# A change to a kernel

A Trainium2 kernel in raw Bass. Each change is traced through the code before it is run; then its result is given, and at the end why.

## The inputs

From the reference program:

~~~python
kernel_name = 'mk_lm_tower_d1_tok_ids1024_r4_bd1f98'
~~~

The reference program's inputs, by name, type and shape:

~~~text
x: int32 [32, 128]
L0_tok_emb0: float32 [5000, 256]
L0_tok_emb1: float32 [5000, 64]
L0_tok_emb2: float32 [40000, 16]
L0_tok_emb3: float32 [217735, 4]
L0_tok_proj0: float32 [256, 256]
L0_tok_proj1: float32 [256, 64]
L0_tok_proj2: float32 [256, 16]
L0_tok_proj3: float32 [256, 4]
L0_attn_W_kqv: float32 [256, 768]
L0_attn_b_kqv: float32 [768]
L0_attn_W_proj: float32 [256, 256]
L0_attn_b_proj: float32 [256]
L0_attn_slopes: float32 [16]
L0_ffn_gate_weight: float32 [32, 256]
L0_ffn_gate_up_proj: float32 [32, 384, 256]
L0_ffn_down_proj: float32 [32, 256, 192]
~~~

## The kernel

This version passes the check below. Parts that the changes do not touch are left out, as marked.

~~~python
import concourse.bass as bass
from concourse import mybir
from contextlib import ExitStack
def kernel_body(
    nc: bass.Bass,
    tokens: bass.AP,
    emb0: bass.AP,
    emb1: bass.AP,
    emb2: bass.AP,
    emb3: bass.AP,
    proj0: bass.AP,
    proj1: bass.AP,
    proj2: bass.AP,
    proj3: bass.AP,
    w_kqv: bass.AP,
    b_kqv: bass.AP,
    w_proj: bass.AP,
    b_proj: bass.AP,
    slopes: bass.AP,
    gate_weight: bass.AP,
    gate_up_proj: bass.AP,
    down_proj: bass.AP,
    out: bass.AP,
):
    fp32, bf16, i32 = mybir.dt.float32, mybir.dt.bfloat16, mybir.dt.int32
    ALU = mybir.AluOpType
    ACT = mybir.ActivationFunctionType
    AX = mybir.AxisListType
    P = 128
    NB, S = tokens.shape
    DM = emb0.shape[1]
    KC = DM // P
    NTOK = NB * S
    EMBS = [emb0, emb1, emb2, emb3]
    PROJS = [proj0, proj1, proj2, proj3]
    WIDTHS = [e.shape[1] for e in EMBS]
    STARTS = [sum(WIDTHS[:n]) for n in range(4)]
    FIRST_ID = [sum(e.shape[0] for e in EMBS[:n]) for n in range(4)]
    EW = sum(WIDTHS)
    ER = EW - KC * P
    H = slopes.shape[0]
    D = DM // H
    NC = 4
    HC = H // NC
    PAIRS = P // (2 * D)
    NE, F2, _ = gate_up_proj.shape
    F = F2 // 2
    F1 = F - P
    CAP = 256
    CC = CAP // P
    XW = DM + NE
    NEG = 1e30
    BIG = float(1 << 24)
    EPS = 1e-5
    QSCALE = -float(D) ** -0.5
    def head_of(c, j):
        return (j // 2) * 2 * PAIRS + 2 * c + j % 2
    xrow = nc.dram_tensor("xrow", (NTOK + CAP, XW), fp32).ap()
    counts_dram = nc.dram_tensor("counts_dram", (NB, NE, S), bf16).ap()
    ctx = ExitStack()
    with ctx:
        def sb(name, shape, dt=fp32):
            return ctx.enter_context(nc.sbuf_tensor(name, shape, dt))
        def pb(name, shape, dt=fp32):
            return ctx.enter_context(nc.psum_tensor(name, shape, dt))
        def sem(name):
            return ctx.enter_context(nc.semaphore(name))
# ... lines 68 to 97 left out
        vbias = sb("vbias", [P, DM])
        pbias = sb("pbias", [P, DM])
        wkqv = sb("wkqv", [P, KC, 3 * DM])
        wq = sb("wq", [P, KC, DM])
# ... lines 102 to 105 left out
        embT = sb("embT", [P, 2, (KC + 1) * P])
        h_all = sb("h_all", [P, NB, DM])
        hb = sb("hb", [P, 2, DM])
        st1 = sb("st1", [P, 2, 6])
        mv1 = sb("mv1", [P, 2, 2])
# ... lines 111 to 150 left out
        before = sb("before", [NB, 2, CAP])
# ... lines 152 to 172 left out
        bank = [pb(f"bank{n}", [P, 512]) for n in range(8)]
# ... lines 174 to 204 left out
        embT_done = sem("embT_done")
        embT_copied = sem("embT_copied")
        h_done = sem("h_done")
        h_copied = sem("h_copied")
        st1_done = sem("st1_done")
        mv1_done = sem("mv1_done")
        var1_ready = sem("var1_ready")
        rs1_ready = sem("rs1_ready")
        hb_ready = sem("hb_ready")
        ln1_ready = sem("ln1_ready")
        ln1T_done = sem("ln1T_done")
# ... lines 216 to 231 left out
        proj_done = sem("proj_done")
        h1_ready = sem("h1_ready")
        st2_done = sem("st2_done")
        mv2_done = sem("mv2_done")
# ... lines 236 to 255 left out
        cnt_out = [sem(f"cnt_out{n}") for n in range(2)]
        cum_in = sem("cum_in")
        cum_clear = sem("cum_clear")
        p1_left = sem("p1_left")
        before_ready = sem("before_ready")
        onehot_ready = sem("onehot_ready")
        rows_done = sem("rows_done")
        count_ready = sem("count_ready")
        row_a = sem("row_a")
        row_b = sem("row_b")
        row_c = sem("row_c")
        rows_ready = sem("rows_ready")
        gidx_copied = sem("gidx_copied")
        sidx_copied = sem("sidx_copied")
        xg_in = [sem(f"xg_in{n}") for n in range(2)]
        gu_in = [sem(f"gu_in{n}") for n in range(2)]
        dn_in = [sem(f"dn_in{n}") for n in range(2)]
        guT_done = sem("guT_done")
        dnT_done = sem("dnT_done")
        wT_copied_act = sem("wT_copied_act")
        wT_copied_dve = sem("wT_copied_dve")
        xgT_done = sem("xgT_done")
        xgT_copied = sem("xgT_copied")
        wcol_ready = sem("wcol_ready")
        gate_done = sem("gate_done")
        silu_ready = sem("silu_ready")
        hT_ready = sem("hT_ready")
        eo_done = sem("eo_done")
        eo_ready = sem("eo_ready")
        added = [sem(f"added{n}") for n in range(2)]
        block = ctx.enter_context(nc.Block())
        AHEAD, BEHIND = 3, 3
        FULL_LO, FULL_HI = BEHIND + 1, NB - AHEAD - 1
        def steps(eng, step):
            for i in range(-AHEAD, FULL_LO):
                step(i, i % 2, lambda lag, i=i: 0 <= i + lag < NB)
            with eng.Fori(FULL_LO // 2, FULL_HI // 2) as t:
                for par in range(2):
                    step(2 * t + par, par, lambda lag: True)
            for i in range(FULL_HI, NB + BEHIND):
                step(i, i % 2, lambda lag, i=i: 0 <= i + lag < NB)
        def known(v):
            return isinstance(v, int)
        def wait(eng, s, v):
            if not known(v) or v > 0:
                eng.wait_ge(s, v)
        @block.sync
        def _(sp):
            sp.dma_start(ids_rows[:], tokens).then_inc(ids_in, 16)
            for n in range(4):
                sp.dma_start(proj_rows[:, :, STARTS[n]:STARTS[n] + WIDTHS[n]],
                             PROJS[n].rearrange("(c p) d -> p c d", p=P)).then_inc(small_in, 16)
            sp.dma_start(gate_rows[:], gate_weight).then_inc(small_in, 16)
            sp.dma_start(bias_rows[:], b_kqv.rearrange("(c p) -> c p", p=P)).then_inc(small_in, 16)
            sp.dma_start(slopes_b[:], slopes.partition_broadcast(P)).then_inc(small_in, 16)
            sp.dma_start(wkqv[:], w_kqv.rearrange("(c p) n -> p c n", p=P)).then_inc(weights_in, 16)
            sp.dma_start(wproj[:], w_proj.rearrange("(c p) n -> p c n", p=P)).then_inc(weights_in, 16)
            sp.dma_start(vbias[:], b_kqv[2 * DM:3 * DM].partition_broadcast(P)).then_inc(weights_in, 16)
            sp.dma_start(pbias[:], b_proj.partition_broadcast(P)).then_inc(weights_in, 16)
            sp.wait_ge(zeros_ready, 1)
            sp.dma_start(xrow[NTOK:NTOK + CAP, :].rearrange("(c p) w -> p c w", p=P), zeros[:]).then_inc(spare_out, 16)
            sp.dma_start(out[NTOK:NTOK + CAP, :].rearrange("(c p) w -> p c w", p=P),
                         zeros[:, :, 0:DM]).then_inc(spare_out, 16)
            def step(i, par, has):
                if has(-1):
                    b, p = i - 1, 1 - par
                    wait(sp, h1_ready, b + 1)
                    sp.dma_start(out[bass.ds(b * S, S), :], h1[:, p, :]).then_inc(h1_out[p], 16)
                if has(-2):
                    b, p = i - 2, par
                    wait(sp, row_ready, b + 1)
                    sp.dma_start(xrow[bass.ds(b * S, S), :], xr[:, p, :]).then_inc(row_out[p], 16)
                if has(-3):
                    b, p = i - 3, 1 - par
                    wait(sp, cnt_copied, b + 1)
                    sp.dma_start(counts_dram[bass.ds(b, 1), :, :].rearrange("b e s -> e (b s)"),
                                 cnt[:, p, :]).then_inc(cnt_out[p], 16)
            steps(sp, step)
            for n in range(2):
                sp.wait_ge(cnt_out[n], 16 * NB // 2)
            sp.dma_start(cum[:], counts_dram).then_inc(cum_in, 16)
            sp.wait_ge(cum_clear, 1)
            sp.dma_start(cum_p[1:NB, :, :], counts_dram[0:NB - 1, :, :]).then_inc(cum_in, 16)
            def load(e, p, t):
                if not (known(e) and e < 2):
                    wait(sp, guT_done, e - 1)
                    wait(sp, dnT_done, e - 1)
                rows = gate_up_proj[bass.ds(e, 1), :, :].rearrange("e (a f) h -> f (e a) h", a=2)
                sp.dma_start(gu[:, p, 0:3:2, :], rows[0:P, :, :]).then_inc(gu_in[p], 16)
                for a in range(2):
                    sp.dma_start(gu[a * F1:(a + 1) * F1, p, 1, :], rows[P:F, a, :]).then_inc(gu_in[p], 16)
                sp.dma_start(dn[:, p, :, :], down_proj[bass.ds(e, 1), :, :].rearrange("e (c p) f -> p (e c) f", p=P)
                             ).then_inc(dn_in[p], 16)
            load(0, 0, 0)
            load(1, 1, 0)
            with sp.Fori(1, NE // 2) as t:
                for p in range(2):
                    load(2 * t + p, p, t)
            for n in range(2):
                sp.wait_ge(added[n], 16 * CC * NE // 2)
        @block.gpsimd
        def _(pool):
            nc.gpsimd.memset(ident[:], 0.0).then_inc(pool_step, 1)
            nc.gpsimd.memset(upper_f[:], 1.0).then_inc(pool_step, 1)
            nc.gpsimd.memset(minus_half[:], -0.5)
            nc.gpsimd.iota(rel_i[:], pattern=[[1, S]], base=0, channel_multiplier=-1)
            nc.gpsimd.iota(part_i[:], pattern=[[0, 1]], base=0, channel_multiplier=1)
            nc.gpsimd.iota(slot_i[:], pattern=[[1, CAP]], base=0, channel_multiplier=0)
            nc.gpsimd.iota(seq_i[:], pattern=[[0, 1]], base=0, channel_multiplier=P)
            nc.gpsimd.iota(slotp_i[:], pattern=[[P, CC]], base=0, channel_multiplier=1)
            pool.wait_ge(pool_step, 2)
            nc.gpsimd.affine_select(out=ident[:], in_=ident[:], compare_op=ALU.not_equal, fill=1.0, base=0,
                                    pattern=[[-1, P]], channel_multiplier=1)
            nc.gpsimd.affine_select(out=upper_f[:], in_=upper_f[:], compare_op=ALU.is_ge, fill=0.0, base=0,
                                    pattern=[[1, P]], channel_multiplier=-1).then_inc(pool_const, 1)
            def prepare_gather(b, p, t):
                wait(pool, embT_done, b - 1)
                wait(pool, gathered[p], 64 * t)
                nc.gpsimd.tensor_copy(idx[:, p, :], ids_all[:, bass.ds(b, 1), :].rearrange("p b n -> p (b n)")
                                      ).then_inc(idx_copied, 1)
                nc.gpsimd.memset(emb[:, p, :], 0.0).then_inc(emb_clear, 1)
                wait(pool, emb_clear, b + 1)
                wait(pool, idx_copied, b + 1)
            def gather(p):
                for n in range(4):
                    nc.gpsimd.indirect_dma_start(
                        out=emb[:, p, STARTS[n]:STARTS[n] + WIDTHS[n]], out_offset=None, in_=EMBS[n],
                        in_offset=bass.IndirectOffsetOnAxis(ap=idx[:, p, n:n + 1], axis=0),
                        bounds_check=EMBS[n].shape[0] - 1, oob_is_err=False).then_inc(gathered[p], 16)
            def step(i, par, has, t):
                if has(-1):
                    b, p = i - 1, 1 - par
                    wait(pool, var2_ready, b + 1)
                    nc.gpsimd.tensor_tensor(rs2[:, p, :], ve2[:, p, :], minus_half[:], ALU.pow).then_inc(rs2_ready, 1)
                if has(2):
                    b, p = i + 2, par
                    wait(pool, var1_ready, b + 1)
                    nc.gpsimd.tensor_tensor(rs1[:, p, :], ve1[:, p, :], minus_half[:], ALU.pow).then_inc(rs1_ready, 1)
                if has(3):
                    prepare_gather(i + 3, 1 - par, t(3))
                if has(0):
                    b, p = i, par
                    wait(pool, h1_ready, b - 1)
                    nc.gpsimd.tensor_tensor(hb[:, p, :], h_all[:, bass.ds(b, 1), :].rearrange("p b n -> p (b n)"),
                                            pbias[:], ALU.add).then_inc(hb_ready, 1)
                if has(3):
                    gather(1 - par)
            pool.wait_ge(ids_ready, 1)
            pool.wait_ge(weights_in, 64)
            for i in range(-AHEAD, FULL_LO):
                step(i, i % 2, lambda lag, i=i: 0 <= i + lag < NB, lambda lag, i=i: (i + lag) // 2)
            with pool.Fori(FULL_LO // 2, FULL_HI // 2) as t:
                for par in range(2):
                    step(2 * t + par, par, lambda lag: True, lambda lag: t + (par + lag) // 2)
            for i in range(FULL_HI, NB + BEHIND):
                step(i, i % 2, lambda lag, i=i: 0 <= i + lag < NB, lambda lag, i=i: (i + lag) // 2)
            pool.wait_ge(spare_out, 32)
            for n in range(2):
                pool.wait_ge(row_out[n], 16 * NB // 2)
                pool.wait_ge(h1_out[n], 16 * NB // 2)
            def fetch(e, p, t):
                wait(pool, rows_ready, e + 1)
                wait(pool, xg_in[p], 16 * CC * t)
                wait(pool, xgT_done, e - 1)
                wait(pool, wcol_ready, e - 1)
                nc.gpsimd.tensor_copy(gidx[:, p, :], rows_all[:, bass.ds(e, 1), :].rearrange("p e c -> p (e c)")
                                      ).then_inc(gidx_copied, 1)
                pool.wait_ge(spare_out, 32)
                wait(pool, gidx_copied, e + 1)
                for c in range(CC):
                    nc.gpsimd.indirect_dma_start(
                        out=xg[:, p, c, :], out_offset=None, in_=xrow,
                        in_offset=bass.IndirectOffsetOnAxis(ap=gidx[:, p, c:c + 1], axis=0),
                        bounds_check=NTOK + CAP - 1, oob_is_err=False).then_inc(xg_in[p], 16)
            def add(e, p, t):
                if known(e) and e == 0:
                    pass
                else:
                    wait(pool, added[1 - p], 16 * CC * (t + p))
                nc.gpsimd.tensor_copy(sidx[:, p, :], rows_all[:, bass.ds(e, 1), :].rearrange("p e c -> p (e c)")
                                      ).then_inc(sidx_copied, 1)
                pool.wait_ge(spare_out, 32)
                wait(pool, eo_ready, e + 1)
                wait(pool, sidx_copied, e + 1)
                for c in range(CC):
                    nc.gpsimd.indirect_dma_start(
                        out=out, out_offset=bass.IndirectOffsetOnAxis(ap=sidx[:, p, c:c + 1], axis=0),
                        in_=eo[:, p, c, :], in_offset=None, bounds_check=NTOK + CAP - 1, oob_is_err=True,
                        compute_op=ALU.add).then_inc(added[p], 16)
            fetch(0, 0, 0)
            fetch(1, 1, 0)
            with pool.Fori(0, NE // 2 - 1) as t:
                for p in range(2):
                    fetch(2 * t + 2 + p, p, t + 1)
                    add(2 * t + p, p, t)
            for p in range(2):
                add(NE - 2 + p, p, NE // 2 - 1)
        @block.scalar
        def _(act):
            def exps(i, p, c):
                wait(act, min_ready, NC * i + c + 1)
                for j in range(HC):
                    last = nc.scalar.activation(sc[:, p, c, j, :], sc[:, p, c, j, :], ACT.Exp,
                                                bias=mn[:, p, c, j:j + 1], scale=-1.0)
                last.then_inc(prob_ready, 1)
            def probT_copy(i, c):
                wait(act, probT_done, NC * i + c + 1)
                wait(act, pv_done, NC * i + c - 1)
                nc.scalar.copy(pT[:, c % 2, :, :], probT_ps[c % 2][:].rearrange("p (j s) -> p j s", j=HC)
                               ).then_inc(probT_copied, 1)
            def step(i, par, has):
                if has(2):
                    b, p = i + 2, par
                    wait(act, embT_done, b + 1)
                    nc.scalar.copy(embT[:, p, 0:KC * P], embT_ps[:, 0:KC * P])
                    nc.scalar.copy(embT[0:ER, p, KC * P:], embT_ps[0:ER, KC * P:(KC + 1) * P]).then_inc(embT_copied, 1)
                if has(0):
                    exps(i, par, 0)
                if has(-1):
                    b, p = i - 1, 1 - par
                    wait(act, yT_done, b + 1)
                    nc.scalar.copy(yT[:, p, :], yT_ps).then_inc(yT_copied, 1)
                if has(2):
                    b = i + 2
                    wait(act, h_done, b + 1)
                    nc.scalar.copy(h_all[:, bass.ds(b, 1), :].rearrange("p b n -> p (b n)"), h_ps).then_inc(h_copied, 1)
                if has(0):
                    exps(i, par, 1)
                    exps(i, par, 2)
                if has(1):
                    b, p = i + 1, 1 - par
                    wait(act, ln1T_done, b + 1)
                    nc.scalar.copy(ln1T[:, p, :], ln1T_ps).then_inc(ln1T_copied, 1)
                if has(0):
                    probT_copy(i, 0)
                    exps(i, par, 3)
                    probT_copy(i, 1)
                if has(-2):
                    b, p = i - 2, par
                    wait(act, ln2T_done, b + 1)
                    nc.scalar.copy(ln2T[:, p, :], ln2T_ps).then_inc(ln2T_copied, 1)
                if has(0):
                    probT_copy(i, 2)
                    probT_copy(i, 3)
                if has(-2):
                    b, p = i - 2, par
                    wait(act, nmax_ready, b + 1)
                    nc.scalar.activation(ex[:, p, :], logits[:, p, :], ACT.Exp, bias=nmax[:, p, :]).then_inc(ex_ready, 1)
            steps(act, step)
            def weights(e, p):
                wait(act, guT_done, e + 1)
                nc.scalar.copy(guT[:, p, 0, :], guT_ps[0][:, 0:F2])
                wait(act, dnT_done, e + 1)
                nc.scalar.copy(dnT[:, p, 0, :], dnT_ps[:, 0:DM])
                nc.scalar.copy(dnT[0:F1, p, 1, :], dnT_ps[0:F1, DM:2 * DM]).then_inc(wT_copied_act, 1)
                wait(act, xgT_done, e + 1)
                nc.scalar.copy(xgT[:, p, :, :], xgT_ps[:].rearrange("p (c s) -> p c s", c=KC)).then_inc(xgT_copied, 1)
            def silus(e):
                wait(act, gate_done, 3 * e + 2)
                wait(act, hT_ready, e)
                nc.scalar.activation(silu_a[:], gate_ps, ACT.Silu)
                nc.scalar.activation(silu_b[:], mixed_ps[0:F1, :], ACT.Silu).then_inc(silu_ready, 1)
            weights(0, 0)
            silus(0)
            with act.Fori(0, NE // 2 - 1) as t:
                for p in range(2):
                    weights(2 * t + 1 + p, 1 - p)
                    silus(2 * t + 1 + p)
            weights(NE - 1, 1)
            silus(NE - 1)
        @block.vector
        def _(dve):
            v = nc.vector
            chain = [0]
            def link(ins):
                chain[0] += 1
                ins.then_inc(dve_step, 1)
                dve.wait_ge(dve_step, chain[0])
# ... lines 534 to 546 left out
            v.tensor_copy(slotp[:], slotp_i[:])
            v.tensor_scalar(spare[:], slotp_i[:], float(NTOK - P), None, ALU.add)
            link(v.tensor_scalar(part_b[:], part_i[:], D, None, ALU.bitwise_and))
            link(v.tensor_scalar(even[:], part_b[:], 0.0, None, ALU.is_equal))
            v.tensor_scalar(odd[:], even[:], -1.0, 1.0, ALU.mult, ALU.add)
            dve.wait_ge(setup_T, 1)
            link(v.tensor_copy(ids_t[:], bank[3][:, 0:NB]))
            for n in range(4):
                v.tensor_scalar(low[:, n, :], ids_t[:], float(FIRST_ID[n]), BIG, ALU.is_lt, ALU.mult)
                last = v.tensor_scalar(shifted[:, n, :], ids_t[:], -float(FIRST_ID[n]), None, ALU.add)
            link(last)
            v.tensor_tensor(ids_all[:].rearrange("p b n -> p n b"), low[:], shifted[:], ALU.add).then_inc(ids_ready, 1)
            dve.wait_ge(setup_T, 2)
            v.tensor_copy(projT[:], bank[0][:].rearrange("p (c n) -> p c n", c=KC))
# ... lines 561 to 575 left out
            for c in range(NC):
                for j in range(HC):
                    last = v.tensor_tensor(bias_neg[:, c, j, :], bias_neg[:, c, j, :], rel[:], ALU.add)
            last.then_inc(setup_ready, 1)
            dve.wait_ge(setup_ready, 1)
            def scores(i, p, c):
                n = NC * i + c
                wait(dve, score_done, n + 1)
                if c == 0:
                    wait(dve, pv_done, NC * (i - 1))
                v.tensor_tensor(sc[:, p, c, :, :], score_ps[c % 2][:].rearrange("p (j s) -> p j s", j=HC),
                                bias_neg[:, c, :, :], ALU.add).then_inc(score_read, 1)
                wait(dve, score_read, n + 1)
                v.tensor_reduce(mn[:, p, c, :], sc[:, p, c, :, :], axis=AX.X, op=ALU.min).then_inc(min_ready, 1)
            def variance(st, mv, ve, b, mv_done, var_ready):
                v.bn_aggr(mv, st).then_inc(mv_done, 1)
                wait(dve, mv_done, b + 1)
                v.tensor_scalar(ve, mv[:, 1:2], EPS, None, ALU.add).then_inc(var_ready, 1)
            def step(i, par, has, t):
                if has(-1):
# ... lines 596 to 606 left out
                if has(2):
                    b, p = i + 2, par
                    wait(dve, h_copied, b + 1)
                    v.bn_stats(st1[:, p, :], h_all[:, bass.ds(b, 1), :].rearrange("p b n -> p (b n)")).then_inc(st1_done, 1)
                    wait(dve, st1_done, b + 1)
                if has(0):
# ... lines 613 to 615 left out
                if has(-1):
                    b, p = i - 1, 1 - par
                    wait(dve, proj_done, b + 1)
                    wait(dve, hb_ready, b + 1)
                    wait(dve, h1_out[p], 16 * t(-1))
                    v.tensor_tensor(h1[:, p, :], proj_ps, hb[:, p, :], ALU.add).then_inc(h1_ready, 1)
                    wait(dve, h1_ready, b + 1)
                    v.bn_stats(st2[:, p, :], h1[:, p, :]).then_inc(st2_done, 1)
                    wait(dve, st2_done, b + 1)
                if has(1):
                    b, p = i + 1, 1 - par
                    wait(dve, qk_done, b + 1)
                    wait(dve, score_done, NC * (b - 1))
                    v.tensor_tensor(qT[:, p, :, :], q_ps, qbias[:].unsqueeze(2).to_broadcast([P, KC, S]), ALU.add)
                    v.scalar_tensor_tensor(kT[:, p, :, 0, :], k_ps, even[:],
                                           kbias_even[:].unsqueeze(2).to_broadcast([P, KC, S]), ALU.mult, ALU.add)
                    v.scalar_tensor_tensor(kT[:, p, :, 1, :], k_ps, odd[:],
                                           kbias_odd[:].unsqueeze(2).to_broadcast([P, KC, S]), ALU.mult, ALU.add
                                           ).then_inc(qk_ready, 1)
                if has(-1):
                    b, p = i - 1, 1 - par
                    variance(st2[:, p, :], mv2[:, p, :], ve2[:, p, :], b, mv2_done, var2_ready)
                if has(1):
# ... lines 639 to 641 left out
                    v.tensor_tensor(vv[:, p, :, 0:D], v_ps.rearrange("p (h d) -> p h d", h=H),
                                    vbias[:].rearrange("p (h d) -> p h d", h=H), ALU.add).then_inc(v_ready, 1)
                if has(2):
                    b, p = i + 2, par
                    wait(dve, rs1_ready, b + 1)
                    wait(dve, ln1T_done, b - 1)
                    v.tensor_scalar(ln1[:, p, :], h_all[:, bass.ds(b, 1), :].rearrange("p b n -> p (b n)"),
                                    mv1[:, p, 0:1], rs1[:, p, :], ALU.subtract, ALU.mult).then_inc(ln1_ready, 1)
                if has(-1):
# ... lines 651 to 665 left out
                if has(-2):
# ... lines 667 to 676 left out
                    wait(dve, cnt_done, b)
                    v.tensor_tensor(seen[:, p, :], seen[:, 1 - p, :], mask[:, p, :], ALU.add).then_inc(seen_ready, 1)
                    wait(dve, ex_ready, b + 1)
                    v.scalar_tensor_tensor(exm[:, p, :], ex[:, p, :], 1.0, mask[:, p, :], ALU.mult, ALU.mult,
# ... lines 681 to 683 left out
                    wait(dve, rsum_ready, b + 1)
                    v.tensor_scalar(xr[:, p, DM:XW], exm[:, p, :], rsum[:, p, :], None, ALU.mult).then_inc(row_ready, 1)
            for i in range(-AHEAD, FULL_LO):
                step(i, i % 2, lambda lag, i=i: 0 <= i + lag < NB, lambda lag, i=i: (i + lag) // 2)
            with dve.Fori(FULL_LO // 2, FULL_HI // 2) as t:
                for par in range(2):
                    step(2 * t + par, par, lambda lag: True, lambda lag: t + (par + lag) // 2)
            for i in range(FULL_HI, NB + BEHIND):
                step(i, i % 2, lambda lag, i=i: 0 <= i + lag < NB, lambda lag, i=i: (i + lag) // 2)
            dve.wait_ge(cum_in, 32)
            def spread(e, p):
                wait(dve, onehot_ready, e - 1)
                v.tensor_scalar(before[:, p, :], slot_row[:], cum_p[:, bass.ds(e, 1), S - 1:S].rearrange("b e s -> b (e s)"),
                                None, ALU.is_lt).then_inc(before_ready, 1)
                wait(dve, before_ready, e + 1)
                wait(dve, rows_done, e - 1)
                v.scalar_tensor_tensor(onehot[:, p, :], slot_row[:],
                                       cum[:, bass.ds(e, 1), S - 1:S].rearrange("b e s -> b (e s)"),
                                       before[:, p, :], ALU.is_lt, ALU.subtract).then_inc(onehot_ready, 1)
            cumrow_ps = eo_ps[:, 0:CC * S].rearrange("p (c s) -> p c s", c=CC)
            base_ps = eo_ps[:, CC * S:CC * S + 2 * CC].rearrange("p (c k) -> p c k", c=CC)
            def number(e, p):
                wait(dve, rows_done, e + 1)
                for c in range(CC):
                    v.tensor_scalar(le[:, p, c, :], cumrow_ps[:, c, :], slotp[:, c:c + 1], None, ALU.is_le, ALU.add,
                                    accum_out=nle[:, p, c:c + 1])
                v.tensor_tensor(t_a[:, p, :], base_ps[:, :, 1], spare[:], ALU.mult).then_inc(row_a, 1)
                wait(dve, row_a, e + 1)
                v.tensor_tensor(t_b[:, p, :], spare[:], t_a[:, p, :], ALU.subtract).then_inc(row_b, 1)
                v.tensor_tensor(t_c[:, p, :], base_ps[:, :, 0], nle[:, p, :], ALU.add).then_inc(row_c, 1)
                wait(dve, row_b, e + 1)
                wait(dve, row_c, e + 1)
                v.tensor_tensor(rows_all[:, bass.ds(e, 1), :].rearrange("p e c -> p (e c)"), t_b[:, p, :], t_c[:, p, :],
                                ALU.add).then_inc(rows_ready, 1)
            def weights(e, p):
                wait(dve, guT_done, e + 1)
                v.tensor_copy(guT[:, p, 1, :], guT_ps[1][:, 0:F2]).then_inc(wT_copied_dve, 1)
            def take_weights(e, p, t):
                wait(dve, xg_in[p], 16 * CC * (t + 1))
                wait(dve, eo_ready, e - 1)
                v.tensor_copy(wcol[:, p, :], xg[:, p, :, bass.ds(e + DM, 1)].rearrange("p c o -> p (c o)")
                              ).then_inc(wcol_ready, 1)
            def gates(e):
                wait(dve, silu_ready, e + 1)
                wait(dve, gate_done, 3 * e + 3)
                wait(dve, eo_done, e)
                v.tensor_tensor(hT_a[:], silu_a[:], up_ps, ALU.mult)
                v.tensor_tensor(hT_b[:], silu_b[:], mixed_ps[F1:P, :], ALU.mult).then_inc(hT_ready, 1)
            def weigh(e, p, t):
                wait(dve, eo_done, e + 1)
                wait(dve, wcol_ready, e + 1)
                wait(dve, added[p], 16 * CC * t)
                for c in range(CC):
                    last = v.tensor_scalar(eo[:, p, c, :], eo_ps[:, c * DM:(c + 1) * DM], wcol[:, p, c:c + 1], None,
                                           ALU.mult)
                last.then_inc(eo_ready, 1)
            spread(0, 0)
            number(0, 0)
            spread(1, 1)
            number(1, 1)
            weights(0, 0)
            take_weights(0, 0, 0)
            def expert(e, p, t, ids, more):
                if ids:
                    spread(e + 2, p)
                gates(e)
                if ids:
                    number(e + 2, p)
                if more:
                    weights(e + 1, 1 - p)
                    take_weights(e + 1, 1 - p, t + p)
                weigh(e, p, t)
            with dve.Fori(0, NE // 2 - 1) as t:
                for p in range(2):
                    expert(2 * t + p, p, t, True, True)
            expert(NE - 2, 0, NE // 2 - 1, False, True)
            expert(NE - 1, 1, NE // 2 - 1, False, False)
        @block.tensor
        def _(pe):
            mm, tr = nc.tensor.matmul, nc.tensor.transpose
            pe.wait_ge(pool_const, 1)
            pe.wait_ge(ids_float, 1)
            tr(bank[3][:, 0:NB], ids_f[:], ident[0:NB, 0:NB]).then_inc(setup_T, 1)
            pe.wait_ge(small_in, 16 * 7)
            for c in range(KC):
                for r in range(KC):
                    tr(bank[0][:, c * DM + r * P:c * DM + (r + 1) * P], proj_rows[:, r, c * P:(c + 1) * P], ident[:])
            for r in range(KC):
                tr(bank[1][0:ER, r * P:(r + 1) * P], proj_rows[:, r, KC * P:EW], ident[:])
                tr(bank[2][:, r * NE:(r + 1) * NE], gate_rows[:, r * P:(r + 1) * P], ident[0:NE, 0:NE])
            tr(bank[2][:, 128:128 + 3 * KC], bias_rows[:], ident[0:3 * KC, 0:3 * KC]).then_inc(setup_T, 1)
            pe.wait_ge(setup_ready, 1)
            def transposed(dst, src, done):
                for c in range(KC):
                    last = tr(dst[:, c * P:(c + 1) * P], src[:, c * P:(c + 1) * P], ident[:])
                last.then_inc(done, 1)
            def score(i, p, c):
                n = NC * i + c
                if c == 0:
                    wait(pe, qk_ready, i + 1)
                wait(pe, score_read, n - 1)
                if c == 1:
                    wait(pe, v_ready, i + 1)
                rows = slice(2 * D * c, 2 * D * (c + 1))
                for r in range(KC):
                    last = mm(score_ps[c % 2][:, r * 2 * S:(r + 1) * 2 * S], qT[rows, p, r, :],
                              kT[rows, p, r, :, :].rearrange("p a s -> p (a s)"), start=True, stop=True)
                last.then_inc(score_done, 1)
            def probT(i, p, c):
                n = NC * i + c
                wait(pe, prob_ready, n + 1)
                wait(pe, probT_copied, n - 1)
                for j in range(HC):
                    last = tr(probT_ps[c % 2][:, j * S:(j + 1) * S], sc[:, p, c, j, :], ident[:])
                last.then_inc(probT_done, 1)
            def pv(i, p, c):
                if c == 0:
                    wait(pe, v_ready, i + 1)
                    wait(pe, y_ready, i)
                wait(pe, probT_copied, NC * i + c + 1)
                for j in range(HC):
                    n = head_of(c, j)
                    last = mm(y_ps[:, n, :], pT[:, c % 2, j, :], vv[:, p, n, :], start=True, stop=True)
                last.then_inc(pv_done, 1)
            def step(i, par, has, t):
                if has(0):
                    score(i, par, 0)
                if has(2):
                    b, p = i + 2, par
                    wait(pe, gathered[p], 64 * (t(2) + 1))
                    wait(pe, ln2T_copied, b - 4)
                    for c in range(KC):
                        tr(embT_ps[:, c * P:(c + 1) * P], emb[:, p, c * P:(c + 1) * P], ident[:])
                    tr(embT_ps[0:ER, KC * P:(KC + 1) * P], emb[:, p, KC * P:EW], ident[:]).then_inc(embT_done, 1)
                if has(0):
                    score(i, par, 1)
                if has(-1):
                    b, p = i - 1, 1 - par
                    wait(pe, y_ready, b + 1)
                    transposed(yT_ps, y[:, p, :], yT_done)
                if has(0):
                    score(i, par, 2)
                if has(2):
                    b, p = i + 2, par
                    wait(pe, embT_copied, b + 1)
                    wait(pe, h_copied, b)
                    for c in range(KC):
                        mm(h_ps, embT[:, p, c * P:(c + 1) * P], projT[:, c, :], start=(c == 0), stop=False)
                    mm(h_ps, embT[0:ER, p, KC * P:(KC + 1) * P], projT_r[:], start=False, stop=True).then_inc(h_done, 1)
                if has(0):
                    score(i, par, 3)
                if has(-1):
                    b, p = i - 1, 1 - par
                    wait(pe, yT_copied, b + 1)
                    wait(pe, h1_ready, b)
                    wait(pe, logit_copied, b - 1)
                    wait(pe, cnt_copied, b - 2)
                    for c in range(KC):
                        last = mm(proj_ps, yT[:, p, c * P:(c + 1) * P], wproj[:, c, :], start=(c == 0), stop=(c == KC - 1))
                    last.then_inc(proj_done, 1)
                if has(1):
                    b, p = i + 1, 1 - par
                    wait(pe, ln1_ready, b + 1)
                    transposed(ln1T_ps, ln1[:, p, :], ln1T_done)
                if has(0):
                    probT(i, par, 0)
                if has(1):
                    b, p = i + 1, 1 - par
                    wait(pe, ln1T_copied, b + 1)
                    wait(pe, score_read, NC * b - 1)
                    for n, w, off in ((0, wq, 0), (1, wkqv, 0)):
                        for r in range(KC):
                            o = (n * KC + r) * S
                            for c in range(KC):
                                last = mm(bank[0][:, o:o + S], w[:, c, off + r * P:off + (r + 1) * P],
                                          ln1T[:, p, c * P:(c + 1) * P], start=(c == 0), stop=(c == KC - 1))
                    last.then_inc(qk_done, 1)
                if has(0):
                    probT(i, par, 1)
                    pv(i, par, 0)
                if has(1):
                    b, p = i + 1, 1 - par
                    wait(pe, score_read, NC * b)
                    for c in range(KC):
                        last = mm(v_ps, ln1T[:, p, c * P:(c + 1) * P], wkqv[:, c, 2 * DM:3 * DM],
                                  start=(c == 0), stop=(c == KC - 1))
                    last.then_inc(v_done, 1)
                if has(0):
                    probT(i, par, 2)
                    pv(i, par, 1)
                if has(-2):
                    b, p = i - 2, par
                    wait(pe, ln2_ready, b + 1)
                    wait(pe, h_copied, NB if known(b) and b + 5 > NB else b + 5)
                    transposed(ln2T_ps, xr[:, p, 0:DM], ln2T_done)
                if has(0):
                    probT(i, par, 3)
                    pv(i, par, 2)
                if has(-3):
                    b, p = i - 3, 1 - par
                    wait(pe, seen_ready, b + 1)
                    wait(pe, cnt_copied, b)
                    wait(pe, logit_copied, b + 1)
                    wait(pe, h1_ready, min(b + 3, NB) if known(b) else b + 3)
                    mm(cnt_ps, mask[:, p, :], upper[:], start=True, stop=False)
                    mm(cnt_ps, seen[:, 1 - p, :], ones[:], start=False, stop=True).then_inc(cnt_done, 1)
                if has(-2):
                    b, p = i - 2, par
                    wait(pe, ln2T_copied, b + 1)
                    wait(pe, logit_copied, b)
                    wait(pe, cnt_copied, b - 1)
                    wait(pe, h1_ready, min(b + 2, NB) if known(b) else b + 2)
                    for c in range(KC):
                        last = mm(logit_ps, ln2T[:, p, c * P:(c + 1) * P], gateT[:, c, :], start=(c == 0), stop=(c == KC - 1))
                    last.then_inc(logit_done, 1)
                if has(0):
                    pv(i, par, 3)
            for i in range(-AHEAD, FULL_LO):
                step(i, i % 2, lambda lag, i=i: 0 <= i + lag < NB, lambda lag, i=i: (i + lag) // 2)
            with pe.Fori(FULL_LO // 2, FULL_HI // 2) as t:
                for par in range(2):
                    step(2 * t + par, par, lambda lag: True, lambda lag: t + (par + lag) // 2)
            for i in range(FULL_HI, NB + BEHIND):
                step(i, i % 2, lambda lag, i=i: 0 <= i + lag < NB, lambda lag, i=i: (i + lag) // 2)
            pe.wait_ge(cnt_copied, NB)
            pe.wait_ge(cum_in, 32)
            def rows(e, p):
                wait(pe, onehot_ready, e + 1)
                wait(pe, rows_ready, e)
                wait(pe, eo_ready, e - 2)
                for c in range(CC):
                    mm(eo_ps[:, c * S:(c + 1) * S], onehot[:, p, c * P:(c + 1) * P],
                       cum[:, bass.ds(e, 1), :].rearrange("b e s -> b (e s)"), start=True, stop=True)
                for c in range(CC):
                    o = CC * S + 2 * c
                    last = mm(eo_ps[:, o:o + 2], onehot[:, p, c * P:(c + 1) * P], seq_col[:], start=True, stop=True)
                last.then_inc(rows_done, 1)
            def weightsT(e, p, t):
                wait(pe, gu_in[p], 48 * (t + 1))
                wait(pe, wT_copied_act, e)
                wait(pe, wT_copied_dve, e)
                for c in range(KC):
                    for m in range(F2 // P):
                        last = tr(guT_ps[c][:, m * P:(m + 1) * P], gu[:, p, m, c * P:(c + 1) * P], ident[:])
                last.then_inc(guT_done, 1)
                wait(pe, dn_in[p], 16 * (t + 1))
                for c in range(KC):
                    tr(dnT_ps[:, c * P:(c + 1) * P], dn[:, p, c, 0:P], ident[:])
                    last = tr(dnT_ps[0:F1, DM + c * P:DM + (c + 1) * P], dn[:, p, c, P:F], ident[:])
                last.then_inc(dnT_done, 1)
            def tokensT(e, p, t):
                wait(pe, xg_in[p], 16 * CC * (t + 1))
                for k in range(KC):
                    for c in range(CC):
                        last = tr(xgT_ps[:, k * CAP + c * P:k * CAP + (c + 1) * P], xg[:, p, c, k * P:(k + 1) * P], ident[:])
                last.then_inc(xgT_done, 1)
            def gate_up(e, p):
                wait(pe, wT_copied_act, e + 1)
                wait(pe, wT_copied_dve, e + 1)
                wait(pe, xgT_copied, e + 1)
                for m, dst in enumerate((gate_ps, mixed_ps, up_ps)):
                    for k in range(KC):
                        last = mm(dst, guT[:, p, k, m * P:(m + 1) * P], xgT[:, p, k, :], start=(k == 0), stop=(k == KC - 1))
                    last.then_inc(gate_done, 1)
            def down(e, p):
                wait(pe, hT_ready, e + 1)
                wait(pe, eo_ready, e)
                wait(pe, rows_ready, min(e + 3, NE) if known(e) else e + 3)
                for c in range(CC):
                    cs = slice(c * P, (c + 1) * P)
                    o = eo_ps[:, c * DM:(c + 1) * DM]
                    mm(o, hT_a[:, cs], dnT[:, p, 0, :], start=True, stop=False)
                    last = mm(o, hT_b[:, cs], dnT[0:F1, p, 1, :], start=False, stop=True)
                last.then_inc(eo_done, 1)
# ... lines 958 to 961 left out
            def expert(e, p, t, ids, more):
                gate_up(e, p)
                if ids:
                    rows(e + 2, p)
                if more:
                    weightsT(e + 1, 1 - p, t + p)
                    tokensT(e + 1, 1 - p, t + p)
                down(e, p)
# ... lines 970 to 974 left out
_INS = ['x', 'L0_tok_emb0', 'L0_tok_emb1', 'L0_tok_emb2', 'L0_tok_emb3', 'L0_tok_proj0', 'L0_tok_proj1', 'L0_tok_proj2',
        'L0_tok_proj3', 'L0_attn_W_kqv', 'L0_attn_b_kqv', 'L0_attn_W_proj', 'L0_attn_b_proj', 'L0_attn_slopes',
        'L0_ffn_gate_weight', 'L0_ffn_gate_up_proj', 'L0_ffn_down_proj']
_SPARE = 256
def kernel(**inputs):
# ... lines 980 to 985 left out
    for name in _INS:
        a = _np.ascontiguousarray(inputs[name])
        arrays[f"in_{name}_dram"] = a
        args.append(nc.dram_tensor(f"in_{name}_dram", a.shape, _mybir.dt.from_np(a.dtype), kind="ExternalInput").ap())
    nb, s = inputs['x'].shape
    dm = inputs['L0_tok_emb0'].shape[1]
    args.append(nc.dram_tensor("out_0_dram", (nb * s + _SPARE, dm), _mybir.dt.float32, kind="ExternalOutput").ap())
# ... lines 993 to 996 left out
~~~

## The check

Each version is built for the chip and then run in the instruction-level simulator with its race detector on. The run must end, and the outputs must be finite and agree with the reference within bounds. A version can fail by a data race, a semaphore race, a deadlock, NaN or inf, wrong values, a read of memory that it has not written, or a refusal by the build. The simulator fills memory that was never written with NaN and refuses most reads of bytes that still belong to an earlier tile.

## Change 1, to the kernel above

~~~diff
--- before.py
+++ after.py
@@ -383,6 +383,16 @@
                         in_offset=bass.IndirectOffsetOnAxis(ap=idx[:, p, n:n + 1], axis=0),
                         bounds_check=EMBS[n].shape[0] - 1, oob_is_err=False).then_inc(gathered[p], 16)
             def step(i, par, has, t):
+                if has(3):
+                    prepare_gather(i + 3, 1 - par, t(3))
+                if has(0):
+                    b, p = i, par
+                    wait(pool, h_copied, b + 1)
+                    wait(pool, h1_ready, b - 1)
+                    nc.gpsimd.tensor_tensor(hb[:, p, :], h_all[:, bass.ds(b, 1), :].rearrange("p b n -> p (b n)"),
+                                            pbias[:], ALU.add).then_inc(hb_ready, 1)
+                if has(3):
+                    gather(1 - par)
                 if has(-1):
                     b, p = i - 1, 1 - par
                     wait(pool, var2_ready, b + 1)
@@ -391,15 +401,6 @@
                     b, p = i + 2, par
                     wait(pool, var1_ready, b + 1)
                     nc.gpsimd.tensor_tensor(rs1[:, p, :], ve1[:, p, :], minus_half[:], ALU.pow).then_inc(rs1_ready, 1)
-                if has(3):
-                    prepare_gather(i + 3, 1 - par, t(3))
-                if has(0):
-                    b, p = i, par
-                    wait(pool, h1_ready, b - 1)
-                    nc.gpsimd.tensor_tensor(hb[:, p, :], h_all[:, bass.ds(b, 1), :].rearrange("p b n -> p (b n)"),
-                                            pbias[:], ALU.add).then_inc(hb_ready, 1)
-                if has(3):
-                    gather(1 - par)
             pool.wait_ge(ids_ready, 1)
             pool.wait_ge(weights_in, 64)
             for i in range(-AHEAD, FULL_LO):
~~~

### Trace

1. The diff, hunk by hunk.
   - Hunk 1 puts `prepare_gather(i + 3, ...)`, the `hb` add and `gather(1 - par)` at the top of Pool's `step`. It adds `wait(pool, h_copied, b + 1)` before the add. Touched: `idx`, `emb`, `hb`, `h_all`, `gathered`, `idx_copied`, `emb_clear`, `hb_ready`.
   - Hunk 2 removes the same three blocks from below the `rs2` and `rs1` pow instructions, which now end the step. Touched by order only: `rs1`, `rs2`, `ve1`, `ve2`. No shape, bank or slot index changes.

2. `h_all` read. The writer is ACT: `nc.scalar.copy(h_all[:, bass.ds(b, 1), :]...).then_inc(h_copied, 1)`, one increment per batch, in batch order. Formerly the add for batch i followed `var1_ready >= i+3`. At i=0 the block now precedes that wait. Is the row written? The new wait is `h_copied >= 1`, and batch 0's copy makes it 1. At i=10 it waits 11; at i=NB-1 it waits NB, exactly the final total. Only ACT increments `h_copied`, and nothing clears it. `pbias` is covered by `weights_in >= 64`. Closed by the added line.

3. `hb` write-after-read. Batch b reuses the slot of b-2, which DVE reads in `v.tensor_tensor(h1[:, p, :], proj_ps, hb[:, p, :], ALU.add).then_inc(h1_ready, 1)`. The moved block keeps `wait(pool, h1_ready, b - 1)`; for b=2 that is 1, batch 0's h1. Closed.

4. Does `prepare_gather` need the waits that now follow it? For b=3 (i=0, slot 1, t=1) it waits `embT_done >= 2`, so PE has read emb of batch 1, and `gathered[1] >= 64`, so batch 1's four DMAs have landed and released `idx`. For b=2 (i=-1) the values are 1 and 64. The memset and idx copy are followed by `emb_clear` and `idx_copied` at b+1 before `gather`. The Trainium skill says only the full completion count shows that a DMA's data landed; 64 is all four. Closed without any variance semaphore.

5. `rs1`, `rs2` writes. Each keeps its own wait, `var1_ready` or `var2_ready` at b+1, now with additional waits ahead of it. DVE's next write of `ve1` for b+2 follows its `wait(dve, rs1_ready, b + 1)` for ln1 of b. Part of the rs2 consumer is left out; its trigger is unchanged and the producer only moves later. Same-slot order is not weakened on Pool's side.

6. Does the later `rs1` form a cycle? DVE step i needs rs1(i+2) for ln1. In the moved block of step i Pool must now first pass these waits on PE, ACT and DVE:
   - `embT_done >= i+2`, batch i+1, from PE step i-1;
   - `h_copied >= i+1`, batch i, from ACT step i-2;
   - `h1_ready >= i-1`, batch i-2, from DVE step i-1.

   That h1 needs `hb_ready >= i-1`, given in Pool step i-2, and `proj_done` from PE step i-1. PE step i-1 needs `gathered` of batch i+1, issued in Pool step i-2. All these edges lead to earlier steps.

7. Prologue and tail of the same question. At i=-3 Pool gathers batch 0. At i=-2 it prepares batch 1 with `embT_done >= 0`, gathers it, then waits `var1_ready >= 1`, which follows from embT, h and the stats of batch 0. At i=-1 it waits `embT_done >= 1`, available from PE step -2. In the last steps `has(3)` is false from i=NB-3; rs2 of batch NB-1 runs at i=NB after `var2_ready >= NB`. No cycle.

8. What did PE learn through `gathered` that it now loses? Before embT(i+2), the gather formerly implied var1 of batch i+1 and var2 of batch i-2. `embT_ps` is single, so its previous copy must be done. PE itself waited `embT_copied >= i+2` before the h matmul of batch i+1, in step i-1. For batch 1 at i=-1 that is `embT_copied >= 1`, waited in step -2. The `ln2T_copied >= b-4` wait remains. In full steps `score(i, par, 0)` has waited `qk_ready >= i+1`, after DVE's h1 of i-2. The bank map is left out; what is lost beyond that is DVE small-statistics work in `mv2` and `ve2`, which reads no PSUM in the printed `variance`.

9. What did DVE learn through `hb_ready`? Its h1 for batch i-1 still waits `proj_done` and `hb_ready` at i, and h1 reads no rs tile. rs1 is consumed behind `rs1_ready`. No printed read relied on the old order.

10. Legality: the add is SBUF to SBUF on GpSimd, and no PSUM operand appears. The wait takes an int or register expression as its neighbours do.

11. Weighing: no fault was found. The riskiest access is the earlier read of `h_all` for `hb`; `wait(pool, h_copied, b + 1)` closes it. The second risk, a Pool and DVE cycle, closes because the moved block's waits on PE, ACT and DVE refer to earlier pipeline steps. The forecast is that the version passes.

Verdict before the run: it passes the check (chance of passing: 93 in 100).

### Result

The version failed with a data race.

~~~text
PsumBankConflict: PSUM bank conflict (core 0): Activation READ(bank4) and the earlier PE WRITE(bank4) both use PSUM bank 4, partitions 0-31, and nothing orders them: the earlier instruction is PE instruction #19 and engine Activation is only synchronized with PE instructions through #16.
Prior Instruction I-2377 :  PE Matmult out=[dt.float32@bank4_set+256:[[512, 84], [1, 128]]] in=[dt.float32@ident_set:[[128, 128], [1, 128]], dt.float32@emb_set+596:[[680, 128], [1, 84]]] start_tensor_calc=True stop_tensor_calc=True is_transpose=True tile_size=(128, 128) tile_position=(0, 0)  update:S[embT_done]++1
Current Instruction I-708 : ACT TensorCopy wait:S[h_done]>=1 out=[dt.float32@h_all_set:[[8192, 128], [1, 256]]] in=[dt.float32@bank4_set:[[512, 128], [1, 256]]]  update:S[h_copied]++1
~~~

## Trying a fix

ACT's copy of `h_ps` for batch 0 (`h_done` >= 1) reads bank4 from column 0. PE #19, the last `embT_ps` transpose of batch 1 (`emb_set+596`), writes the same bank at column 256, and ACT is ordered only after PE #16. Formerly Pool waited `var1_ready >= 1` at i=-2 before gathering batch 1; DVE's statistics wait `h_copied >= 1`, so PE's wait on `gathered` implied the copy. Moving `gather(1 - par)` above that wait removes this. PE's own `wait(pe, h_copied, b)` comes only before the h matmul, after the transposes. From i=0 on, `score(i, par, 0)` restores it through `qk_ready`. The repair must order batch b's transposes after `h_copied >= b`; a wait at the bank's writer does so and leaves Pool's new order intact.

~~~diff
--- before.py
+++ after.py
@@ -814,4 +814,5 @@
                     wait(pe, gathered[p], 64 * (t(2) + 1))
                     wait(pe, ln2T_copied, b - 4)
+                    wait(pe, h_copied, b)
                     for c in range(KC):
                         tr(embT_ps[:, c * P:(c + 1) * P], emb[:, p, c * P:(c + 1) * P], ident[:])
~~~

At i=-1 PE now waits `h_copied >= 1` before batch 1's transposes. ACT makes that copy in its step -2, from an `h_done` that PE has already given, so no cycle arises. In full steps the value is i+2, already implied by `qk_ready`; in the tail it never exceeds NB-1. The other moved accesses keep their own waits. The remaining risk is a hidden order in left-out lines or bank assignments. Chance of passing: 92 in 100.

The patched version passed the check.

The run confirms that the added wait removes the conflict, and that no hidden fault in left-out lines fails the check; the patched version was not run on a chip. The patch cures the fault: batch 1's transposes now start after ACT's copy of batch 0. It gives up only that overlap, which the original order did not have either, and keeps the whole of the change. From i=0 on the wait repeats order that `qk_ready` already gives.

## Why change 1 failed

The rule that decides the case is in the message and on the PSUM page of the Trainium skill: two engines on one bank and quadrant need ordering, whether or not they touch the same columns. Here the other two transposes also write columns 0 to 255, over `h_ps` itself. Before the change the gather's completion carried ACT's read to PE. The new Pool wait on `h_copied` does not replace that: it sits under `has(0)`, which is false at i=-2, and in later steps its count, i+1, is two short of the h_copied >= i+3 that the old order gave before the gather of batch i+3. On a chip an overlap raises a collision or loses `h`; DMA delay may hide it (not run).

The trace in hindsight. Step 8 went wrong. It counted correctly that the gather had implied var1 of batch i+1, then concluded "what is lost beyond that is DVE small-statistics work". The chain was not followed back: var1 follows `bn_stats`, which follows `wait(dve, h_copied, b + 1)`, and that wait stands for ACT's PSUM read. The call of `variance` for `st1` is in left-out lines; that it follows `bn_stats` is inferred from its inputs. The step covered full steps with `qk_ready` and, for i=-1, tested only `embT_copied >= 1`, which says nothing about the later `h_ps` copy.

The bank map is not printed, but the message puts `h_ps` and `embT_ps` in bank4, and waits point to a third region there. `transposed(ln2T_ps, ...)` waits for `h_copied` at b+5, the `h` just issued, and the embedding transposes wait for `ln2T_copied`. That suggests that `ln2T_ps` shares the bank too. In the failing version the embedding transposes have no `h_copied` wait of their own, and at i=-1 no earlier PE wait on `h_copied` covers them.

Step 9's closing sentence, "No printed read relied on the old order", holds at most for DVE: ACT's printed copy of `h_ps` relied on it. Step 11 repeats the error by ranking only the `h_all` read and a cycle. Step 2's `h_copied` wait is sound for that SBUF read, but gives no order at i=-2.

To carry over. When a DMA issue moves ahead of a semaphore wait, follow that wait back to every engine's access it implied and see whether consumers of the DMA relied on it, for reuse of PSUM or of SBUF. Do this separately for prologue and tail steps, where guards such as `has(0)` can remove the other waits.
